# A change to a kernel

A Trainium2 kernel in Tile for eight cores. Each change is traced through the code before it is run; then its result is given, and at the end why.

## The inputs

From the reference program:

~~~python
kernel_name = 'mk_recurrent_d1_jaxref_r4_bee71b'
~~~

The reference program's inputs, by name, type and shape, before any split over the cores:

~~~text
L0_attn_x: bfloat16 [8, 512, 512]
L0_attn_W_in: bfloat16 [2048, 512]
L0_attn_conv_w: bfloat16 [1024, 1, 4]
L0_attn_conv_b: bfloat16 [1024]
L0_attn_W_x: bfloat16 [33, 1024]
L0_attn_A_log: bfloat16 [1024, 16]
L0_attn_dt_bias: bfloat16 [1024]
L0_attn_out_W: bfloat16 [512, 1024]
L0_attn_D: bfloat16 [1024]
L0_ffn_ln1_w: bfloat16 [512]
L0_ffn_ln2_w: bfloat16 [512]
L0_ffn_Wq: bfloat16 [512, 512]
L0_ffn_Wk: bfloat16 [512, 512]
L0_ffn_Wv: bfloat16 [512, 512]
L0_ffn_Wo: bfloat16 [512, 512]
L0_ffn_A: bfloat16 [512, 16]
L0_ffn_B: bfloat16 [16, 2048]
L0_ffn_W_in_base: bfloat16 [2048, 512]
L0_ffn_W_up_base: bfloat16 [2048, 512]
L0_ffn_W_down: bfloat16 [512, 2048]
~~~

## The kernel

This version passes the check below.

~~~python
import contextlib
import concourse.bass as bass
import concourse.tile as tile
from concourse import mybir
F32 = mybir.dt.float32
BF = mybir.dt.bfloat16
OP = mybir.AluOpType
ACT = mybir.ActivationFunctionType
AX = mybir.AxisListType
GROUP = [list(range(8))]
def input_shard_spec():
    return {"L0_attn_x": (("core_a", "core_b", "hbm"), None, None)}
def kernel(tc, ins, outs):
    nc = tc.nc
    out = outs[0]
    x_in = ins["L0_attn_x"]
    PE, DVE, SC, GP, SP = nc.tensor, nc.vector, nc.scalar, nc.gpsimd, nc.sync
    TC = 64
    NCH = 512 // TC
    NSTEP = NCH * 4
    with contextlib.ExitStack() as es:
        cp = es.enter_context(tc.sbuf_pool(name="cp", bufs=1))
        wp = es.enter_context(tc.sbuf_pool(name="wp", bufs=2))
        pmm = es.enter_context(tc.psum_pool(name="pmm", bufs=3))
        parg = es.enter_context(tc.psum_pool(name="parg", bufs=1))
        pyp = es.enter_context(tc.psum_pool(name="pyp", bufs=1))
        es.enter_context(tc.manual_schedule())
        pend = []
        live = [0]
        def pop1():
            n, fn, _ = pend.pop(0)
            fn()
            live[0] -= n
        def mm_tile(shape, dt=F32):
            while live[0] >= 3:
                pop1()
            live[0] += 1
            return pmm.tile(shape, dt, name="mm", tag="mm")
        def after(fn, key=None, n=1):
            pend.append((n, fn, key))
        def need(*keys):
            while any(k in keys for _, _, k in pend):
                pop1()
        def flush():
            while pend:
                pop1()
        late = []
        def half_start():
            todo = late[:]
            late.clear()
            for fn in todo:
                fn()
            flush()
        def t1k(dt=BF, shape=(128, 512)):
            return wp.tile(list(shape), dt, name="t1k", tag="t1k", bufs=4)
        def t1p():
            return wp.tile([128, 512], BF, name="t1p", tag="t1p", bufs=5)
        x_sb = cp.tile([128, 4, 512], BF, name="x_sb")
        xv = x_in[0].rearrange("(tt p) d -> p tt d", p=128)
        SP.dma_start(out=x_sb[:, 0, :], in_=xv[:, 0, :])
        cw = cp.tile([128, 8, 4], BF, name="cw")
        SC.dma_start(out=cw[:], in_=ins["L0_attn_conv_w"][:, 0, :].rearrange("(j p) k -> p j k", p=128))
        winx = cp.tile([128, 4, 1024], BF, name="winx", tag="W0")
        winz = cp.tile([128, 4, 1024], BF, name="winz", tag="W1")
        W_in = ins["L0_attn_W_in"]
        for q in range(2):
            SP.dma_start_transpose(winx[:, :, q * 512:(q + 1) * 512], W_in[q * 512:(q + 1) * 512, :])
        wx_n = cp.tile([33, 1024], BF, name="wx_n", tag="qk")
        SC.dma_start(out=wx_n[:], in_=ins["L0_attn_W_x"][:, :])
        al = wp.tile([128, 8, 16], BF, name="al", bufs=1)
        SC.dma_start(out=al[:], in_=ins["L0_attn_A_log"][:, :].rearrange("(j g) s -> g j s", g=128))
        cbm = cp.tile([128, 1024], BF, name="cbm", tag="w2")
        DVE.memset(cbm[:], 0.0)
        SC.dma_start(out=cbm[0:1, :], in_=ins["L0_attn_conv_b"][:].unsqueeze(0))
        dtb = wp.tile([128, 8], BF, name="dtb", bufs=1)
        SC.dma_start(out=dtb[:], in_=ins["L0_attn_dt_bias"][:].rearrange("(p j) -> p j", p=128))
        dcol = cp.tile([128, 8], BF, name="dcol")
        SP.dma_start(out=x_sb[:, 1:4, :], in_=xv[:, 1:4, :])
        SP.dma_start(out=dcol[:], in_=ins["L0_attn_D"][:].rearrange("(j p) -> p j", p=128))
        ln1 = cp.tile([128, 4], BF, name="ln1")
        ln2 = cp.tile([128, 4], BF, name="ln2")
        SP.dma_start(out=ln1[:], in_=ins["L0_ffn_ln1_w"][:].rearrange("(k p) -> p k", p=128))
        SP.dma_start(out=ln2[:], in_=ins["L0_ffn_ln2_w"][:].rearrange("(k p) -> p k", p=128))
        setup = cp.tile([128, 3, 128], F32, name="setup")
        identf = setup[:, 0, :]
        ident = cp.tile([128, 128], BF, name="ident")
        GP.memset(identf, 1.0)
        GP.affine_select(out=identf, in_=identf, compare_op=OP.is_equal, fill=0.0, base=0,
                         pattern=[[-1, 128]], channel_multiplier=1)
        GP.tensor_copy(ident[:], identf)
        caus = cp.tile([128, 128], BF, name="caus")
        GP.memset(caus[:], 1.0)
        GP.affine_select(out=caus[:], in_=caus[:], compare_op=OP.is_ge, fill=0.0, base=0,
                         pattern=[[1, 128]], channel_multiplier=-1)
        SC.preload_act_table_set("exp_and_others")
        ones = cp.tile([128, 128], BF, name="ones")
        DVE.memset(ones[:], 0.5)
        onesm = setup[:, 1, :]
        DVE.memset(onesm, 1.0 / 1024.0)
        xs = cp.tile([128, 8, 515], BF, name="xs", tag="B1")
        DVE.memset(xs[:, :, 0:3], 0.0)
        abuf = []
        for i in range(2):
            a = cp.tile([128, 32, TC], F32, name=f"abuf{i}")
            DVE.memset(a[:, :, 0:1], 0.0)
            abuf.append(a)
        mlo = cp.tile([128, 1], F32, name="mlo")
        DVE.tensor_reduce(mlo[:], setup[:, 0, 1::32], AX.X, OP.add)
        maskj = cp.tile([128, 8], F32, name="maskj")
        maskh = cp.tile([128, 8], BF, name="maskh")
        DVE.tensor_reduce(maskj[:], identf.rearrange("p (s j) -> p j s", j=8), AX.X, OP.add)
        DVE.tensor_scalar(maskh[:], maskj[:], 0.5, None, OP.mult)
        cmz = [cp.tile([128, 66 * 32], BF, name=f"cmz{i}") for i in range(2)]
        mv = cp.tile([128, 4, 2], F32, name="mv")
        rs = cp.tile([128, 2, 4], F32, name="rs")
        mhalf = cp.tile([128, 2, 4], F32, name="mhalf")
        DVE.memset(mhalf[:], -0.5)
        xnT = cp.tile([128, 4, 512], BF, name="xnT", tag="xnT")
        h1T = cp.tile([128, 4, 512], BF, name="h1T", tag="h1T")
        h2T = cp.tile([128, 4, 512], BF, name="h2T")
        def ln_stats(lo, hi):
            for tt in range(lo, hi):
                st = wp.tile([128, 6], F32, name="st")
                DVE.bn_stats(st[:], x_sb[:, tt, :])
                DVE.bn_aggr(mv[:, tt, :], st[:])
            DVE.tensor_scalar(rs[:, 0, lo:hi], mv[:, lo:hi, 1], 1e-5, None, OP.add)
            DVE.tensor_scalar(rs[:, 1, lo:hi], mv[:, lo:hi, 1], 1.0 + 1e-6, 1e-11, OP.mult, OP.add)
            GP.tensor_tensor(rs[:, :, lo:hi], rs[:, :, lo:hi], mhalf[:, :, lo:hi], OP.pow)
        def xn_tile(tt, w):
            xn = t1k()
            DVE.tensor_scalar(xn[:], x_sb[:, tt, :], mv[:, tt, 0:1], rs[:, w, tt:tt + 1], OP.subtract, OP.mult)
            return xn
        def xnT_tile(tt, xn):
            pt = mm_tile([128, 4, 128], BF)
            for k in range(4):
                PE.transpose(pt[:, k, :], xn[:, k * 128:(k + 1) * 128], ident[:])
            after(lambda: DVE.tensor_copy(xnT[:, :, tt * 128:(tt + 1) * 128], pt[:]), "xnT")
        cdiag = cp.tile([128, 8, 4, 128], BF, name="cdiag", tag="B2")
        cwf = cp.tile([128, 8, 4], F32, name="cwf")
        def cdiag_dve(j):
            for k in range(4):
                DVE.tensor_scalar(cdiag[:, j, k, :], ident[:], cwf[:, j, k:k + 1], None, OP.mult)
        ln_stats(0, 1)
        DVE.tensor_scalar(cwf[:], cw[:], 0.5, None, OP.mult)
        DVE.memset(cmz[0][:], 0.0)
        xn0 = xn_tile(0, 0)
        cdiag_dve(0)
        xnT_tile(0, xn0)
        flush()
        cdiag_dve(1)
        cdiag_dve(2)
        ef = setup[:, 2, :].rearrange("p (s j) -> p s j", j=8)
        SC.activation(ef.rearrange("p s j -> p j s"), al[:], ACT.Exp)
        for j in range(4, 8):
            for k in range(4):
                SC.activation(cdiag[:, j, k, :], ident[:], ACT.Copy, scale=cwf[:, j, k:k + 1])
        SC.preload_act_table_set("silu_and_others")
        efm = setup[:, 2, :]
        e3 = wp.tile([128, 3, 128], BF, name="e3", bufs=1)
        for k in range(2):
            GP.tensor_copy(e3[:, k, :], efm)
        GP.tensor_tensor(e3[:, 2, :], efm, e3[:, 0, :], OP.subtract)
        atr = cp.tile([128, 4, 8, 128], BF, name="atr")
        ad = nc.dram_tensor("a_rows", [3, 128, 128], BF)
        SP.dma_start(out=ad[:, :, :].rearrange("k g m -> g k m"), in_=e3[:])
        for r in range(4):
            SP.dma_start(out=atr[32 * r:32 * r + 3, :, :, :].rearrange("k c q m -> k c (q m)"),
                         in_=ad[:, :, :].rearrange("k (c r q) m -> r k c (q m)", c=4, r=4)[r])
        ddiag = cp.tile([128, 8, 128], BF, name="ddiag")
        dcf = cp.tile([128, 8], F32, name="dcf")
        GP.tensor_copy(dcf[:], dcol[:])
        for j in range(8):
            GP.tensor_scalar(ddiag[:, j, :], ident[:], dcf[:, j:j + 1], 0.5, OP.mult, OP.mult)
        wxT = cp.tile([128, 8, 33], BF, name="wxT")
        wrep = cp.tile([128, 2, 8, 128], BF, name="wrep", tag="na")
        for jh in range(2):
            p = mm_tile([128, 4, 128])
            for j4 in range(4):
                j = jh * 4 + j4
                for k in range(4):
                    PE.matmul(p[:, j4, :], winx[:, k, j * 128:(j + 1) * 128], xnT[:, k, 0:128],
                              start=(k == 0), stop=(k == 3))
            live[0] -= 1
            DVE.tensor_copy(xs[:, jh * 4:jh * 4 + 4, 3:131], p[:])
            if jh == 0:
                cdiag_dve(3)
                pw = mm_tile([128, 8, 34], BF)
                for k in range(8):
                    PE.transpose(pw[:, k, 0:33], wx_n[:, k * 128:(k + 1) * 128], ident[0:33, 0:33])
                DVE.tensor_copy(wxT[:], pw[:, :, 0:33])
                live[0] -= 1
        dts = wp.tile([128, 1], F32, name="dts", bufs=1)
        DVE.tensor_reduce(dts[:], dtb[:], AX.X, OP.add)
        for w in range(2):
            SC.copy(wrep[:, w, :, :].rearrange("p k (s j) -> p k s j", j=8),
                    wxT[:, :, 16 * w:16 * w + 16].unsqueeze(3).to_broadcast([128, 8, 16, 8]))
        dtm = cp.tile([128, 1], F32, name="dtm")
        acol = cp.tile([128, 128], F32, name="acol")
        def dt_consts():
            pm = mm_tile([128, 129])
            PE.matmul(pm[:, 0:1], onesm, dts[:], start=True, stop=True)
            PE.transpose(pm[:, 1:129], efm, identf)
            DVE.tensor_copy(dtm[:], pm[:, 0:1])
            DVE.tensor_scalar(acol[:], pm[:, 1:129], -1.0, None, OP.mult)
            live[0] -= 1
        ln_stats(1, 4)
        xns = [xn_tile(tt, 0) for tt in range(1, 4)]
        scratch = [nc.dram_tensor(f"xsc{c}", [8, 128, TC], BF) for c in range(NCH)]
        sz = cp.tile([128, 8, 512], BF, name="sz")
        st_ = [dict() for _ in range(4)]
        def inproj():
            need("xnT")
            for j in range(8):
                p = mm_tile([128, 384])
                for k in range(4):
                    PE.matmul(p[:], winx[:, k, j * 128:(j + 1) * 128], xnT[:, k, 128:512],
                              start=(k == 0), stop=(k == 3))
                after(lambda j=j, p=p: SC.copy(xs[:, j, 131:515], p[:]), f"xs{j // 4}")
                yield 0.8
        def zproj(lo, hi):
            need("xnT")
            for j in range(lo, hi):
                p = mm_tile([128, 512])
                for k in range(4):
                    PE.matmul(p[:], winz[:, k, j * 128:(j + 1) * 128], xnT[:, k, :],
                              start=(k == 0), stop=(k == 3))
                def c(j=j, p=p):
                    th = t1k()
                    SC.activation(th[:], p[:], ACT.Tanh, scale=0.5)
                    DVE.scalar_tensor_tensor(sz[:, j, :], th[:], 1.0, p[:], OP.add, OP.mult)
                after(c, "sz")
                yield 1.0
        def conv(P):
            xc = cp.tile([128, 8, 128], BF, name=f"xc{P}")
            st_[P]["xc"] = xc
            for jh in range(2):
                need(f"xs{jh}")
                p = mm_tile([128, 4, 128])
                for j4 in range(4):
                    j = jh * 4 + j4
                    for k in range(4):
                        PE.matmul(p[:, j4, :], cdiag[:, j, k, :], xs[:, j, P * 128 + k:P * 128 + k + 128],
                                  start=(k == 0), stop=False)
                    PE.matmul(p[:, j4, :], cbm[:, j * 128:(j + 1) * 128], ones[:], start=False, stop=True)
                def c(jh=jh, p=p):
                    pf = p[:].rearrange("p j t -> p (j t)")
                    xo = xc[:, jh * 4:jh * 4 + 4, :].rearrange("p j t -> p (j t)")
                    if P == 0:
                        SC.activation(xo, pf, ACT.Silu, scale=2.0)
                    else:
                        th = t1k()
                        SC.activation(th[:], pf, ACT.Tanh)
                        DVE.scalar_tensor_tensor(xo, th[:], 1.0, pf, OP.add, OP.mult)
                    if jh == 1:
                        for cc in range(1 if P == 0 else 2):
                            SP.dma_start(out=scratch[P * 2 + cc][:, :, :].rearrange("j g t -> g j t"),
                                         in_=xc[:, :, cc * TC:(cc + 1) * TC])
                after(c, f"xc{P}")
                yield 2.0
        def pqs(Ps):
            for P in Ps:
                need(f"xc{P}")
                xc = st_[P]["xc"]
                pq = mm_tile([128, 3, 128])
                for w in range(3):
                    for k in range(8):
                        lw = wxT[:, k, 32:33].to_broadcast([128, 128]) if w == 0 else wrep[:, w - 1, k, :]
                        PE.matmul(pq[:, w, :], lw, xc[:, k, :], start=(k == 0), stop=(k == 7))
                def c2(P=P, pq=pq, vm=None):
                    dt = wp.tile([128, 128], F32, name="dt")
                    DVE.scalar_tensor_tensor(dt[:], pq[:, 0, :], dtm[:], vm[:], OP.add, OP.max)
                    dh = wp.tile([128, 128], BF, name="dh")
                    DVE.tensor_copy(dh[:], dt[:])
                    rr = cp.tile([128, 128], BF, name=f"rr{P}")
                    DVE.scalar_tensor_tensor(rr[:], dh[:], mlo[:], dt[:], OP.mult, OP.subtract)
                    bdt = cp.tile([128, 128], BF, name=f"bdt{P}")
                    DVE.tensor_tensor(bdt[:], pq[:, 1, :], dt[:], OP.mult)
                    cb = cp.tile([128, 128], BF, name=f"cb{P}")
                    SC.copy(cb[:], pq[:, 2, :])
                    a0 = cp.tile([128, 2, 128], BF, name=f"a0{P}")
                    for cc in range(2):
                        SC.activation(a0[:, cc, :], acol[:], ACT.Exp, scale=dt[:, cc * TC:cc * TC + 1])
                    st_[P].update(rr=rr, bdt=bdt, cb=cb, a0=a0)
                    st_[P][f"done{P}"] = True
                    live[0] -= 1
                def c(P=P, pq=pq, c2=c2):
                    vm = wp.tile([128, 128], F32, name="vm")
                    DVE.tensor_scalar(vm[:], pq[:, 0, :], dtm[:], 30.0, OP.add, OP.min)
                    SC.activation(vm[:], vm[:], ACT.Exp)
                    SC.activation(vm[:], vm[:], ACT.Ln, bias=1.0)
                    late.append(lambda: c2(vm=vm))
                after(c, f"pq{P}", 0)
                yield 1.6
        us, pas, hs = {}, {}, {}
        HALF = "half"
        def uload(n):
            if n >= NSTEP:
                return
            c, pc = divmod(n, 4)
            if f"done{c // 2}" not in st_[c // 2]:
                run_until(c // 2)
            u = wp.tile([128, 32, TC], BF, name="u", bufs=4)
            SP.dma_start(out=u[:].rearrange("p g t -> p (g t)"),
                         in_=scratch[c][:, pc * 32:(pc + 1) * 32, :].rearrange("j g t -> j (g t)")
                         .unsqueeze(0).to_broadcast([16, 8, 32 * TC]))
            us[n] = u
        def umul(n, e, bs=(0, 1)):
            if n >= NSTEP:
                return
            c, pc = divmod(n, 4)
            P, cc = divmod(c, 2)
            u = us[n]
            gs = slice(pc * 32, (pc + 1) * 32)
            for b in bs:
                ub = u[:, b * 16:b * 16 + 16, :]
                e.tensor_tensor(ub, ub, st_[P]["bdt"][:, cc * TC:(cc + 1) * TC].unsqueeze(1)
                                .to_broadcast([128, 16, TC]), OP.mult)
            if c > 0 and 1 in bs:
                tmp = wp.tile([128, 32], F32, name="tmp")
                GP.tensor_tensor(tmp[:], st_[P]["a0"][:, cc, gs], hs[c - 1][:, gs, TC - 1], OP.mult)
                GP.tensor_tensor(u[:, :, 0], u[:, :, 0], tmp[:], OP.add)
        def args(n):
            if n >= NSTEP:
                return
            c, pc = divmod(n, 4)
            P, cc = divmod(c, 2)
            pas[n] = [parg.tile([128, 8, TC], F32, name=f"arg{r}") for r in range(4)]
            for q in range(8):
                for r in range(4):
                    PE.matmul(pas[n][r][:, q, :], atr[32 * r:32 * r + 3, pc, q, :],
                              st_[P]["rr"][32 * r:32 * r + 3, cc * TC:(cc + 1) * TC], start=True, stop=True)
        def exps(n, b):
            if n >= NSTEP:
                return
            a = abuf[n % 2]
            for r in (2 * b, 2 * b + 1):
                SC.activation(a[:, r * 8:r * 8 + 8, 1:TC], pas[n][r][:, :, 1:TC], ACT.Exp)
        def scan(n, b):
            c, pc = divmod(n, 4)
            if c not in hs:
                hs[c] = wp.tile([128, 128, TC], BF, name="h")
            lo = pc * 32 + b * 16
            DVE.tensor_tensor_scan(hs[c][:, lo:lo + 16, :].rearrange("p g t -> p (g t)"),
                                   abuf[n % 2][:, b * 16:b * 16 + 16, :].rearrange("p g t -> p (g t)"),
                                   us[n][:, b * 16:b * 16 + 16, :].rearrange("p g t -> p (g t)"),
                                   0.0, OP.mult, OP.add)
        def cmz_write(c):
            P, cc = divmod(c, 2)
            DVE.tensor_tensor(cmz[c % 2][:, 32:32 + 64 * 32].rearrange("p (t x) -> p t x", x=32)[:, :, 0:8],
                              st_[P]["cb"][:, cc * TC:(cc + 1) * TC].unsqueeze(2).to_broadcast([128, TC, 8]),
                              maskh[:].unsqueeze(1).to_broadcast([128, TC, 8]), OP.mult)
        def ycalc(c):
            P, cc = divmod(c, 2)
            S = st_[P]
            cz = cmz[c % 2]
            tsl = slice(cc * TC, (cc + 1) * TC)
            py = pyp.tile([128, 4, 128], F32, name="py")
            yT = wp.tile([128, 4, 128], BF, name="yT")
            h = hs[c]
            for s in range(4):
                for t4 in range(4):
                    for i in range(4):
                        t = s * 16 + i * 4 + t4
                        o = 32 + 32 * t - 8 * t4
                        PE.matmul(py[32 * i:32 * i + 32, s, :], cz[:, o:o + 32], h[:, :, t],
                                  start=(t4 == 0), stop=(t4 == 3), skip_group_check=True)
            after(lambda: SC.copy(yT[:], py[:]), f"yT{c}", 0)
            yield 1.8
            yield HALF
            need(f"yT{c}")
            p2 = mm_tile([128, TC, 8])
            for s in range(4):
                PE.matmul(p2[:, s * 16:s * 16 + 16, :].rearrange("p t j -> p (t j)"), yT[:, s, :], ident[:],
                          start=True, stop=False, skip_group_check=True)
            for j in range(8):
                PE.matmul(p2[:, :, j], ddiag[:, j, :], S["xc"][:, j, tsl], start=False, stop=True,
                          skip_group_check=True)
            szc = sz[:, :, c * TC:(c + 1) * TC]
            after(lambda: DVE.tensor_tensor(szc, p2[:].rearrange("p t j -> p j t"), szc, OP.mult), f"yg{c}")
            yield 0.7
        g2 = cp.tile([128, 4, 512], BF, name="g2", tag="xnT")
        W = {}
        def outproj(P):
            need(f"yg{2 * P}", f"yg{2 * P + 1}", f"g2{P}")
            p = mm_tile([128, 512])
            for j in range(8):
                PE.matmul(p[:], sz[:, j, P * 128:(P + 1) * 128], W["owT"][:, j, :], start=(j == 0), stop=(j == 7))
            fin = t1k()
            fo = t1k()
            DVE.scalar_tensor_tensor(fin[:], p[:], 0.5, g2[:, P, :], OP.mult, OP.mult)
            live[0] -= 1
            DVE.tensor_tensor(fo[:], fin[:], x_sb[:, P, :], OP.add)
            ev = cp.tile([128, 8, 512], BF, name="ev", tag=("W0", "W1", "B1", "B2")[P])
            with tc.collective(replica_groups=GROUP, shared_outs=[ev[:]], sems=1) as cc:
                (recv,) = cc.sems
                cc.remote_dma_broadcast_einops(ev[:], fo[:], remote_sem=recv, repeat="R p f -> S p R f")
                cc.wait_inc(recv, 16, acquire=[ev[:]])
            SP.dma_start(out=out[:, P * 128:(P + 1) * 128, :].rearrange("r p f -> p r f"), in_=ev[:])
        def load_z():
            for q in range(2):
                SP.dma_start_transpose(winz[:, :, q * 512:(q + 1) * 512], W_in[1024 + q * 512:1536 + q * 512, :])
        def load_qk(w):
            if w == 0:
                W["wqkT"] = cp.tile([128, 2, 4, 512], BF, name="wqkT", tag="C1")
            SP.dma_start_transpose(W["wqkT"][:, w, :, :], ins[("L0_ffn_Wq", "L0_ffn_Wk")[w]][:, :])
        def load_vo():
            W["wvo"] = cp.tile([128, 2, 4, 512], BF, name="wvo", tag="C2")
            SP.dma_start(out=W["wvo"][:, 0, :, :], in_=ins["L0_ffn_Wv"][:, :].rearrange("(k p) d -> p k d", p=128))
            SP.dma_start(out=W["wvo"][:, 1, :, :], in_=ins["L0_ffn_Wo"][:, :].rearrange("(k p) d -> p k d", p=128))
            W["am"] = cp.tile([128, 4, 16], BF, name="am")
            SP.dma_start(out=W["am"][:], in_=ins["L0_ffn_A"][:, :].rearrange("(k p) r -> p k r", p=128))
        def htrans():
            xh = xn_tile(0, 1)
            for tt in range(4):
                nxt = xn_tile(tt + 1, 1) if tt < 3 else None
                if tt % 2 == 0:
                    yield HALF
                pt = mm_tile([128, 4, 128], BF)
                for k in range(4):
                    PE.transpose(pt[:, k, :], xh[:, k * 128:(k + 1) * 128], ident[:])
                xh = nxt
                def c(tt=tt, pt=pt):
                    sl = slice(tt * 128, (tt + 1) * 128)
                    DVE.tensor_tensor(h1T[:, :, sl], pt[:], ln1[:].unsqueeze(2).to_broadcast([128, 4, 128]), OP.mult)
                    DVE.tensor_tensor(h2T[:, :, sl], pt[:], ln2[:].unsqueeze(2).to_broadcast([128, 4, 128]), OP.mult)
                after(c, "hT")
                yield 1.2
        w2 = cp.tile([128, 4, 256], BF, name="w2", tag="w2x")
        vw = cp.tile([128, 4, 16, 17], BF, name="vw")
        woa = wp.tile([128, 4, 4, 16], BF, name="woa", bufs=1)
        qk = [None]
        def qkproj(w):
            need("hT")
            if qk[0] is None:
                qk[0] = cp.tile([128, 2, 4, 512], BF, name="qk", tag="qk")
            for m in range(4):
                p = mm_tile([128, 512])
                for k in range(4):
                    PE.matmul(p[:], W["wqkT"][:, w, k, m * 128:(m + 1) * 128], h1T[:, k, :],
                              start=(k == 0), stop=(k == 3))
                after(lambda m=m, p=p: SC.copy(qk[0][:, w, m, :], p[:]), "qk")
                yield 1.0
        def woa_stage():
            wvo, am = W["wvo"], W["am"]
            pw = mm_tile([128, 4, 16])
            for e in range(4):
                for o in range(4):
                    PE.matmul(pw[:, e, :], wvo[:, 1, o, e * 128:(e + 1) * 128], am[:, o, :],
                              start=(o == 0), stop=(o == 3))
            GP.memset(woa[:], 0.0)
            GP.memset(vw[:, :, :, 16:17], 1.0)
            def c():
                for i in range(4):
                    SC.copy(woa[32 * i:32 * i + 32, :, i, :], pw[32 * i:32 * i + 32, :, :])
            after(c, "woa")
            yield 0.7
        def w2_stage():
            need("woa")
            for d in range(4):
                p = mm_tile([128, 4, 64])
                for e in range(4):
                    PE.matmul(p[:, e, :], W["wvo"][:, 0, e, d * 128:(d + 1) * 128],
                              woa[:, e, :, :].rearrange("p h r -> p (h r)"), start=True, stop=True)
                after(lambda d=d, p=p: SC.copy(w2[:, d, :], p[:].rearrange("p e m -> p (e m)")), "w2")
                yield 0.3
        def vw_stage():
            need("w2", "hT")
            for tt in range(4):
                p = mm_tile([128, 256])
                for k in range(4):
                    PE.matmul(p[:], h1T[:, k, tt * 128:(tt + 1) * 128], w2[:, k, :], start=(k == 0), stop=(k == 3))
                after(lambda tt=tt, p=p: SC.copy(vw[:, tt, :, 0:16], p[:].rearrange("p (h r) -> p h r", r=16)), "vw")
                yield 0.6
        scale = 1.0 / (32.0 ** 0.5)
        na_ = [None]
        def scores(i, mp, pts):
            need("qk")
            rows = slice(32 * i, 32 * i + 32)
            for kt in range(4):
                n = 512 - 128 * kt
                per = 2 if n <= 256 else 1
                for m0 in range(0, 2, per):
                    p = mm_tile([128, per, n])
                    for q in range(per):
                        m = mp * 2 + m0 + q
                        PE.matmul(p[:, q, :], qk[0][rows, 1, m, kt * 128:(kt + 1) * 128],
                                  qk[0][rows, 0, m, kt * 128:512], start=True, stop=True)
                    after(lambda p=p, m0=m0, per=per, kt=kt, n=n: SC.activation(
                        pts[:, m0:m0 + per, kt, 0:n], p[:], ACT.Exp, scale=scale), ("pt", i, mp))
                    yield 0.55
            after(lambda: DVE.tensor_tensor(
                pts[:, :, :, 0:128], pts[:, :, :, 0:128],
                caus[:].unsqueeze(1).unsqueeze(1).to_broadcast([128, 2, 4, 128]), OP.mult), ("pt", i, mp), 0)
        def pv(i, mp, pts):
            need(("pt", i, mp), "vw")
            if na_[0] is None:
                na_[0] = cp.tile([128, 4, 16, 17], F32, name="na", tag="na")
            na = na_[0]
            p = mm_tile([128, 4, 2, 17])
            for qt in range(4):
                for m in range(2):
                    for kt in range(qt + 1):
                        o = (qt - kt) * 128
                        PE.matmul(p[:, qt, m, :], pts[:, m, kt, o:o + 128], vw[:, kt, (mp * 2 + m) * 4 + i, :],
                                  start=(kt == 0), stop=(kt == qt))
            def c():
                for m in range(2):
                    DVE.tensor_copy(na[:, :, (mp * 2 + m) * 4 + i, :], p[:, :, m, :])
            after(c, "na")
            yield 1.2
        def attn_scores():
            prev = None
            for g in range(8):
                i, mp = divmod(g, 2)
                pts = cp.tile([128, 2, 4, 512], BF, name="pts", tag="C2" if g % 2 else "C1")
                yield from scores(i, mp, pts)
                if prev is not None:
                    yield from pv(*prev)
                prev = (i, mp, pts)
            yield from pv(*prev)
        rec = cp.tile([128, 4, 16], F32, name="rec")
        at = cp.tile([128, 4, 16], F32, name="at")
        md = cp.tile([128, 4, 16], BF, name="md")
        hac = cp.tile([128, 4, 16], F32, name="hac")
        mdT = cp.tile([128, 512], BF, name="mdT")
        def attn_end1():
            need("na", "hT")
            na = na_[0]
            am = W["am"]
            ha = mm_tile([128, 4, 16])
            for tt in range(4):
                for k in range(4):
                    PE.matmul(ha[:, tt, :], h2T[:, k, tt * 128:(tt + 1) * 128], am[:, k, :],
                              start=(k == 0), stop=(k == 3))
            after(lambda: SC.copy(hac[:], ha[:]), "hac")
            DVE.reciprocal(rec[:], na[:, :, :, 16])
            yield HALF
            tmps = []
            for tt in range(4):
                tmp = t1k(F32, (128, 16, 16))
                GP.tensor_tensor(tmp[:], na[:, tt, :, 0:16], rec[:, tt, :].unsqueeze(2).to_broadcast([128, 16, 16]), OP.mult)
                tmps.append(tmp)
            GP.memset(mdT[:], 0.0)
            yield HALF
            for tt in range(4):
                DVE.tensor_reduce(at[:, tt, :], tmps[tt][:].rearrange("p h r -> p r h"), AX.X, OP.add)
            SC.activation(at[:], at[:], ACT.Tanh)
            yield HALF
            need("hac")
            DVE.scalar_tensor_tensor(md[:], at[:], 0.1, hac[:], OP.mult, OP.mult)
            yield HALF
            pt = mm_tile([16, 512], BF)
            for tt in range(4):
                PE.transpose(pt[:, tt * 128:(tt + 1) * 128], md[:, tt, :], ident[:])
            after(lambda: SC.copy(mdT[0:16, :], pt[:]), "mdT")
            W["mdT"] = True
            yield 0.4
        hm = [None, None]
        def load_gu(fg):
            w = cp.tile([128, 2, 4, 512], BF, name="wgu", tag=("W0", "W1")[fg % 2])
            SP.dma_start_transpose(w[:, 0, :, :], ins["L0_ffn_W_in_base"][fg * 512:(fg + 1) * 512, :])
            SP.dma_start_transpose(w[:, 1, :, :], ins["L0_ffn_W_up_base"][fg * 512:(fg + 1) * 512, :])
            W["gu", fg] = w
        def load_bm():
            bm = cp.tile([128, 2048], BF, name="bm", tag="h1T")
            GP.memset(bm[:], 0.0)
            SP.dma_start(out=bm[0:16, :], in_=ins["L0_ffn_B"][:, :])
            W["bm"] = bm
        def load_wd(hf):
            w = cp.tile([128, 8, 512], BF, name="wd", tag=("C1", "C2")[hf])
            SP.dma_start_transpose(w[:], ins["L0_ffn_W_down"][:, hf * 1024:(hf + 1) * 1024])
            W["wd", hf] = w
        def load_ow():
            W["owT"] = cp.tile([128, 8, 512], BF, name="owT", tag="qk")
            SP.dma_start_transpose(W["owT"][:], ins["L0_attn_out_W"][:, :])
        def ffn_f(f):
            fg, f4 = divmod(f, 4)
            fs = slice(f4 * 128, (f4 + 1) * 128)
            wgu = W["gu", fg]
            if hm[f // 8] is None:
                hm[f // 8] = cp.tile([128, 8, 512], BF, name="hm", tag=("B1", "B2")[f // 8])
            up = t1p()
            pu = mm_tile([128, 512])
            for k in range(4):
                PE.matmul(pu[:], wgu[:, 1, k, fs], h2T[:, k, :], start=(k == 0), stop=(k == 3))
            after(lambda: SC.mul(up[:], pu[:], 0.5))
            yield 1.0
            need("mdT")
            pg = mm_tile([128, 512])
            for k in range(4):
                PE.matmul(pg[:], wgu[:, 0, k, fs], h2T[:, k, :], start=(k == 0), stop=False)
            PE.matmul(pg[:], W["bm"][:, f * 128:(f + 1) * 128], mdT[:], start=False, stop=True)
            def c():
                th = t1k()
                SC.activation(th[:], pg[:], ACT.Tanh, scale=0.5)
                gt = t1p()
                DVE.scalar_tensor_tensor(gt[:], th[:], 1.0, pg[:], OP.add, OP.mult)
                GP.tensor_tensor(hm[f // 8][:, f % 8, :], up[:], gt[:], OP.mult)
            after(c, "hm")
            yield 1.2
        def down(tt):
            need("hm")
            p = mm_tile([128, 512])
            for f in range(16):
                PE.matmul(p[:], hm[f // 8][:, f % 8, tt * 128:(tt + 1) * 128], W["wd", f // 8][:, f % 8, :],
                          start=(f == 0), stop=(f == 15))
                if f == 7:
                    yield 2.0
            def c():
                v = t1k()
                xn = xn_tile(tt, 0)
                DVE.tensor_tensor(v[:], p[:], xn[:], OP.add)
                th = t1k()
                SC.activation(th[:], v[:], ACT.Tanh, scale=0.5)
                DVE.scalar_tensor_tensor(g2[:, tt, :], th[:], 1.0, v[:], OP.add, OP.mult)
            after(c, f"g2{tt}")
            yield 2.0
        def call(fn, *a):
            fn(*a)
            yield 0.0
        def mark(P):
            need(f"pq{P}")
            st_[P][f"done{P}"] = True
            yield 0.0
        def background():
            yield from inproj()
            yield from conv(1)
            yield HALF
            yield from pqs([1])
            yield from zproj(0, 8)
            W["z"] = True
            yield from htrans()
            yield from conv(2)
            yield from woa_stage()
            yield from conv(3)
            yield from qkproj(0)
            yield from pqs([2, 3])
            yield from call(load_gu, 0)
            yield from w2_stage()
            yield from qkproj(1)
            yield from call(load_gu, 1)
            yield from vw_stage()
            yield from attn_scores()
            yield from call(load_bm)
            yield from attn_end1()
            yield from call(load_wd, 0)
            yield from call(load_wd, 1)
            yield from call(load_ow)
            for f in range(16):
                if f in (6, 10):
                    yield from call(load_gu, f // 4 + 1)
                yield from ffn_f(f)
            for tt in range(4):
                yield from down(tt)
                if tt < 3:
                    W["g2", tt] = True
        bg = background()
        fg = []
        debt = [0.0]
        def step1():
            src = fg[0] if fg and "z" in W else bg
            try:
                return next(src)
            except StopIteration:
                if fg and src is fg[0]:
                    fg.pop(0)
                    return 0.0
                return None
        def pull(b):
            debt[0] = min(debt[0] + b, b)
            while debt[0] > 0 and live[0] < 3:
                cst = step1()
                if cst is None:
                    return
                if cst == HALF:
                    return
                debt[0] -= cst
        def run_until(P):
            while f"done{P}" not in st_[P]:
                if f"xc{P}" and late:
                    half_start()
                    continue
                next(bg)
        for _ in conv(0):
            pass
        flush()
        SC.preload_act_table_set("natural_log_exp_and_others")
        st_[0]["done0"] = True
        for n in range(3):
            uload(n)
        SP.dma_start(out=scratch[1][:, :, :].rearrange("j g t -> g j t"), in_=st_[0]["xc"][:, :, TC:2 * TC])
        dt_consts()
        for _ in pqs([0]):
            pass
        for tt in range(1, 4):
            xnT_tile(tt, xns[tt - 1])
        flush()
        half_start()
        DVE.memset(cmz[1][:], 0.0)
        args(0)
        exps(0, 0)
        exps(0, 1)
        args(1)
        umul(0, DVE)
        BUD = 2.5
        extra = {0: load_z, 1: lambda: load_qk(0), 2: lambda: load_qk(1), 3: load_vo}
        for n in range(NSTEP):
            scan(n, 0)
            exps(n + 1, 0)
            if n == 0:
                umul(1, DVE)
            half_start()
            exps(n + 1, 1)
            umul(n + 2, GP, (0,))
            uload(n + 3)
            if n in extra:
                extra[n]()
            pull(BUD)
            scan(n, 1)
            if n % 4 == 3:
                cmz_write(n // 4)
            half_start()
            args(n + 2)
            umul(n + 2, GP, (1,))
            if n % 4 == 0 and n > 0:
                fg.append(ycalc(n // 4 - 1))
            pull(BUD)
        fg.append(ycalc(NCH - 1))
        P = 0
        while True:
            r = step1()
            while P < 3 and ("g2", P) in W:
                outproj(P)
                P += 1
            if r is None:
                break
            if r == HALF:
                half_start()
        flush()
        outproj(3)
~~~

## The check

Each version is built for the chip and then run in the instruction-level simulator with its race detector on. The run must end, and the outputs must be finite and agree with the reference within bounds. A version can fail by a data race, a semaphore race, a deadlock, NaN or inf, wrong values, a read of memory that it has not written, or a refusal by the build. The simulator fills memory that was never written with NaN and refuses most reads of bytes that still belong to an earlier tile. Tile gives a tile its slot at its first write; tiles of one tag take their slots in the order in which the code first writes them, while other ready work may be reordered; a deadlock over slots is found when the kernel is built.

## Change 1, to the kernel above

~~~diff
--- before.py
+++ after.py
@@ -28,7 +28,7 @@
         pend = []
         live = [0]
         def pop1():
-            n, fn, _ = pend.pop(0)
+            n, fn, _, _ = pend.pop(0)
             fn()
             live[0] -= n
         def mm_tile(shape, dt=F32):
@@ -36,10 +36,10 @@
                 pop1()
             live[0] += 1
             return pmm.tile(shape, dt, name="mm", tag="mm")
-        def after(fn, key=None, n=1):
-            pend.append((n, fn, key))
+        def after(fn, key=None, n=1, act=False):
+            pend.append((n, fn, key, act))
         def need(*keys):
-            while any(k in keys for _, _, k in pend):
+            while any(k in keys for _, _, k, _ in pend):
                 pop1()
         def flush():
             while pend:
@@ -215,7 +215,7 @@
                 for k in range(4):
                     PE.matmul(p[:], winx[:, k, j * 128:(j + 1) * 128], xnT[:, k, 128:512],
                               start=(k == 0), stop=(k == 3))
-                after(lambda j=j, p=p: SC.copy(xs[:, j, 131:515], p[:]), f"xs{j // 4}")
+                after(lambda j=j, p=p: SC.copy(xs[:, j, 131:515], p[:]), f"xs{j // 4}", act=True)
                 yield 0.8
         def zproj(lo, hi):
             need("xnT")
@@ -364,10 +364,12 @@
                         o = 32 + 32 * t - 8 * t4
                         PE.matmul(py[32 * i:32 * i + 32, s, :], cz[:, o:o + 32], h[:, :, t],
                                   start=(t4 == 0), stop=(t4 == 3), skip_group_check=True)
-            after(lambda: SC.copy(yT[:], py[:]), f"yT{c}", 0)
+            after(lambda: SC.copy(yT[:], py[:]), f"yT{c}", 0, act=True)
             yield 1.8
             yield HALF
-            need(f"yT{c}")
+            while "z" not in W:
+                yield HALF
+            need(f"yT{c}", "sz")
             p2 = mm_tile([128, TC, 8])
             for s in range(4):
                 PE.matmul(p2[:, s * 16:s * 16 + 16, :].rearrange("p t j -> p (t j)"), yT[:, s, :], ident[:],
@@ -438,7 +440,7 @@
                 for k in range(4):
                     PE.matmul(p[:], W["wqkT"][:, w, k, m * 128:(m + 1) * 128], h1T[:, k, :],
                               start=(k == 0), stop=(k == 3))
-                after(lambda m=m, p=p: SC.copy(qk[0][:, w, m, :], p[:]), "qk")
+                after(lambda m=m, p=p: SC.copy(qk[0][:, w, m, :], p[:]), "qk", act=True)
                 yield 1.0
         def woa_stage():
             wvo, am = W["wvo"], W["am"]
@@ -452,7 +454,7 @@
             def c():
                 for i in range(4):
                     SC.copy(woa[32 * i:32 * i + 32, :, i, :], pw[32 * i:32 * i + 32, :, :])
-            after(c, "woa")
+            after(c, "woa", act=True)
             yield 0.7
         def w2_stage():
             need("woa")
@@ -461,7 +463,7 @@
                 for e in range(4):
                     PE.matmul(p[:, e, :], W["wvo"][:, 0, e, d * 128:(d + 1) * 128],
                               woa[:, e, :, :].rearrange("p h r -> p (h r)"), start=True, stop=True)
-                after(lambda d=d, p=p: SC.copy(w2[:, d, :], p[:].rearrange("p e m -> p (e m)")), "w2")
+                after(lambda d=d, p=p: SC.copy(w2[:, d, :], p[:].rearrange("p e m -> p (e m)")), "w2", act=True)
                 yield 0.3
         def vw_stage():
             need("w2", "hT")
@@ -469,7 +471,7 @@
                 p = mm_tile([128, 256])
                 for k in range(4):
                     PE.matmul(p[:], h1T[:, k, tt * 128:(tt + 1) * 128], w2[:, k, :], start=(k == 0), stop=(k == 3))
-                after(lambda tt=tt, p=p: SC.copy(vw[:, tt, :, 0:16], p[:].rearrange("p (h r) -> p h r", r=16)), "vw")
+                after(lambda tt=tt, p=p: SC.copy(vw[:, tt, :, 0:16], p[:].rearrange("p (h r) -> p h r", r=16)), "vw", act=True)
                 yield 0.6
         scale = 1.0 / (32.0 ** 0.5)
         na_ = [None]
@@ -486,7 +488,7 @@
                         PE.matmul(p[:, q, :], qk[0][rows, 1, m, kt * 128:(kt + 1) * 128],
                                   qk[0][rows, 0, m, kt * 128:512], start=True, stop=True)
                     after(lambda p=p, m0=m0, per=per, kt=kt, n=n: SC.activation(
-                        pts[:, m0:m0 + per, kt, 0:n], p[:], ACT.Exp, scale=scale), ("pt", i, mp))
+                        pts[:, m0:m0 + per, kt, 0:n], p[:], ACT.Exp, scale=scale), ("pt", i, mp), act=True)
                     yield 0.55
             after(lambda: DVE.tensor_tensor(
                 pts[:, :, :, 0:128], pts[:, :, :, 0:128],
@@ -532,7 +534,7 @@
                 for k in range(4):
                     PE.matmul(ha[:, tt, :], h2T[:, k, tt * 128:(tt + 1) * 128], am[:, k, :],
                               start=(k == 0), stop=(k == 3))
-            after(lambda: SC.copy(hac[:], ha[:]), "hac")
+            after(lambda: SC.copy(hac[:], ha[:]), "hac", act=True)
             DVE.reciprocal(rec[:], na[:, :, :, 16])
             yield HALF
             tmps = []
@@ -552,15 +554,17 @@
             pt = mm_tile([16, 512], BF)
             for tt in range(4):
                 PE.transpose(pt[:, tt * 128:(tt + 1) * 128], md[:, tt, :], ident[:])
-            after(lambda: SC.copy(mdT[0:16, :], pt[:]), "mdT")
+            after(lambda: SC.copy(mdT[0:16, :], pt[:]), "mdT", act=True)
             W["mdT"] = True
             yield 0.4
         hm = [None, None]
-        def load_gu(fg):
-            w = cp.tile([128, 2, 4, 512], BF, name="wgu", tag=("W0", "W1")[fg % 2])
-            SP.dma_start_transpose(w[:, 0, :, :], ins["L0_ffn_W_in_base"][fg * 512:(fg + 1) * 512, :])
-            SP.dma_start_transpose(w[:, 1, :, :], ins["L0_ffn_W_up_base"][fg * 512:(fg + 1) * 512, :])
-            W["gu", fg] = w
+        def load_w(which, hf):
+            w = cp.tile([128, 4, 1024], BF, name="wgu", tag=("W0", "W1")[hf])
+            nm = ("L0_ffn_W_in_base", "L0_ffn_W_up_base")[which]
+            for q in range(2):
+                SP.dma_start_transpose(w[:, :, q * 512:(q + 1) * 512],
+                                       ins[nm][hf * 1024 + q * 512:hf * 1024 + (q + 1) * 512, :])
+            W[which, hf] = w
         def load_bm():
             bm = cp.tile([128, 2048], BF, name="bm", tag="h1T")
             GP.memset(bm[:], 0.0)
@@ -573,29 +577,30 @@
         def load_ow():
             W["owT"] = cp.tile([128, 8, 512], BF, name="owT", tag="qk")
             SP.dma_start_transpose(W["owT"][:], ins["L0_attn_out_W"][:, :])
-        def ffn_f(f):
-            fg, f4 = divmod(f, 4)
-            fs = slice(f4 * 128, (f4 + 1) * 128)
-            wgu = W["gu", fg]
+        def up_f(f):
+            need("hT")
             if hm[f // 8] is None:
                 hm[f // 8] = cp.tile([128, 8, 512], BF, name="hm", tag=("B1", "B2")[f // 8])
-            up = t1p()
+            fs = slice((f % 8) * 128, (f % 8 + 1) * 128)
             pu = mm_tile([128, 512])
             for k in range(4):
-                PE.matmul(pu[:], wgu[:, 1, k, fs], h2T[:, k, :], start=(k == 0), stop=(k == 3))
-            after(lambda: SC.mul(up[:], pu[:], 0.5))
+                PE.matmul(pu[:], W[1, f // 8][:, k, fs], h2T[:, k, :], start=(k == 0), stop=(k == 3))
+            after(lambda: SC.mul(hm[f // 8][:, f % 8, :], pu[:], 0.5), act=True)
             yield 1.0
+        def gate_f(f):
             need("mdT")
+            fs = slice((f % 8) * 128, (f % 8 + 1) * 128)
             pg = mm_tile([128, 512])
             for k in range(4):
-                PE.matmul(pg[:], wgu[:, 0, k, fs], h2T[:, k, :], start=(k == 0), stop=False)
+                PE.matmul(pg[:], W[0, f // 8][:, k, fs], h2T[:, k, :], start=(k == 0), stop=False)
             PE.matmul(pg[:], W["bm"][:, f * 128:(f + 1) * 128], mdT[:], start=False, stop=True)
             def c():
                 th = t1k()
                 SC.activation(th[:], pg[:], ACT.Tanh, scale=0.5)
                 gt = t1p()
                 DVE.scalar_tensor_tensor(gt[:], th[:], 1.0, pg[:], OP.add, OP.mult)
-                GP.tensor_tensor(hm[f // 8][:, f % 8, :], up[:], gt[:], OP.mult)
+                hf = hm[f // 8][:, f % 8, :]
+                GP.tensor_tensor(hf, hf, gt[:], OP.mult)
             after(c, "hm")
             yield 1.2
         def down(tt):
@@ -622,23 +627,23 @@
             need(f"pq{P}")
             st_[P][f"done{P}"] = True
             yield 0.0
-        def background():
+        def halves(k):
+            for _ in range(k):
+                yield HALF
+        def main_stream():
             yield from inproj()
             yield from conv(1)
             yield HALF
             yield from pqs([1])
-            yield from zproj(0, 8)
-            W["z"] = True
             yield from htrans()
             yield from conv(2)
             yield from woa_stage()
             yield from conv(3)
+            W["hmfree"] = True
             yield from qkproj(0)
             yield from pqs([2, 3])
-            yield from call(load_gu, 0)
             yield from w2_stage()
             yield from qkproj(1)
-            yield from call(load_gu, 1)
             yield from vw_stage()
             yield from attn_scores()
             yield from call(load_bm)
@@ -647,40 +652,62 @@
             yield from call(load_wd, 1)
             yield from call(load_ow)
             for f in range(16):
-                if f in (6, 10):
-                    yield from call(load_gu, f // 4 + 1)
-                yield from ffn_f(f)
+                while (0, f // 8) not in W:
+                    yield HALF
+                yield from gate_f(f)
             for tt in range(4):
                 yield from down(tt)
-                if tt < 3:
-                    W["g2", tt] = True
-        bg = background()
-        fg = []
+                W["g2", tt] = True
+        def fill_stream():
+            yield from halves(4)
+            yield from zproj(0, 8)
+            W["z"] = True
+            yield from call(load_w, 1, 0)
+            yield from halves(2)
+            yield from call(load_w, 1, 1)
+            while "hmfree" not in W:
+                yield HALF
+            yield from halves(3)
+            for f in range(16):
+                yield from up_f(f)
+                if f == 9:
+                    yield from call(load_w, 0, 0)
+            yield from halves(2)
+            yield from call(load_w, 0, 1)
+        y_streams = []
+        main, fill = main_stream(), fill_stream()
+        dead = set()
         debt = [0.0]
-        def step1():
-            src = fg[0] if fg and "z" in W else bg
-            try:
-                return next(src)
-            except StopIteration:
-                if fg and src is fg[0]:
-                    fg.pop(0)
-                    return 0.0
-                return None
         def pull(b):
             debt[0] = min(debt[0] + b, b)
-            while debt[0] > 0 and live[0] < 3:
-                cst = step1()
-                if cst is None:
+            blocked = set()
+            while debt[0] > 0:
+                src = next((g for g in y_streams + [main, fill] if id(g) not in dead and id(g) not in blocked), None)
+                if src is None:
                     return
+                if live[0] >= 3:
+                    if pend and pend[0][3]:
+                        pop1()
+                        continue
+                    return
+                try:
+                    cst = next(src)
+                except StopIteration:
+                    dead.add(id(src))
+                    keep.append(src)
+                    continue
                 if cst == HALF:
+                    blocked.add(id(src))
+                else:
+                    debt[0] -= cst
+        keep = []
+        def run_until(P):
+            for _ in range(40):
+                if f"done{P}" in st_[P]:
                     return
-                debt[0] -= cst
-        def run_until(P):
-            while f"done{P}" not in st_[P]:
-                if f"xc{P}" and late:
-                    half_start()
-                    continue
-                next(bg)
+                half_start()
+                pull(5.0)
+            raise RuntimeError("prep not reached")
         for _ in conv(0):
             pass
         flush()
@@ -703,6 +730,7 @@
         args(1)
         umul(0, DVE)
         BUD = 2.5
+        P_out = [0]
         extra = {0: load_z, 1: lambda: load_qk(0), 2: lambda: load_qk(1), 3: load_vo}
         for n in range(NSTEP):
             scan(n, 0)
@@ -723,18 +751,20 @@
             args(n + 2)
             umul(n + 2, GP, (1,))
             if n % 4 == 0 and n > 0:
-                fg.append(ycalc(n // 4 - 1))
+                y_streams.append(ycalc(n // 4 - 1))
             pull(BUD)
-        fg.append(ycalc(NCH - 1))
-        P = 0
-        while True:
-            r = step1()
-            while P < 3 and ("g2", P) in W:
-                outproj(P)
-                P += 1
-            if r is None:
-                break
-            if r == HALF:
-                half_start()
+            if n >= 29 and P_out[0] < 3 and ("g2", P_out[0]) in W:
+                outproj(P_out[0])
+                P_out[0] += 1
+        y_streams.append(ycalc(NCH - 1))
+        while any(id(g) not in dead for g in y_streams + [main, fill]):
+            half_start()
+            pull(4.0)
+            if P_out[0] < 3 and ("g2", P_out[0]) in W:
+                outproj(P_out[0])
+                P_out[0] += 1
+        while P_out[0] < 3:
+            outproj(P_out[0])
+            P_out[0] += 1
         flush()
         outproj(3)
~~~

### Trace

1. The hunks in order, without judgement.
 a. `pend` entries gain a fourth field `act`; `pop1`, `after` and `need` follow it.
 b. `act=True` goes on the `xs`, `yT`, `qk`, `woa`, `w2`, `vw`, `pt`, `hac`, `mdT` and `up` callbacks. Their tiles are `mm` (3 PSUM slots) and `py` (1 slot).
 c. `ycalc` now emits its first part at once, then loops on `while "z" not in W: yield HALF`. It touches `py`, `yT` (pool `wp`, bufs=2), `p2` and `sz`.
 d. `load_gu` becomes `load_w(which, hf)`, `[128, 4, 1024]` on tags W0/W1.
 e. `ffn_f` is split into `up_f` (writes `hm`, tags B1/B2) and `gate_f` (in-place multiply on GpSimd).
 f. `background` is split into `main_stream` and `fill_stream`; `zproj` moves to `fill_stream`. `pull`, `run_until` and the tail are rewritten.

2. Hunk a. Is every tuple shape consistent? `pop1` unpacks `n, fn, _, _`, `need` unpacks `_, _, k, _`, and `pull` reads `pend[0][3]`. All appends go through `after`. FIFO order is kept, since every early pop takes entry 0. This closes.

3. Hunk d, sizes. The old `wgu` was 2·4·512·2 = 8192 bytes per partition; the new one is 4·1024·2 = 8192. The space is unchanged. `up` no longer needs a `t1p` tile.

4. Hunk d, ownership. W0 held `winx`, last read in `inproj`. `fill` can be stepped only when `main` is blocked or dead, because `next(g for g in y_streams + [main, fill] ...)` tries `main` first. The first `HALF` of `main` comes after `conv(1)`, so `inproj` is already emitted. `load_w(1, 1)` follows all of `zproj`. `load_w(0, 0)` follows `up_f(9)`, past the eight readers of W[1,0]. `load_w(0, 1)` follows `up_f(15)`. This closes.

5. Hunk e. Can `gate_f(f)` use `hm` before `up_f(f)` fills it? `gate_f` for f < 8 waits for key (0,0), set after `up_f(9)`; f ≥ 8 waits for (0,1), set after all of them. The `SC.mul` callbacks stand earlier in the FIFO than the gate callbacks. B1 is taken after `W["hmfree"]`, set once `conv(3)` has read `xs` and `cdiag`. The operands are all SBUF for GpSimd. This closes.

6. The tail: `outproj(2)` puts `ev` on B1 while `down(3)` reads `hm[0]`. `W["g2", 2] = True` is set in the same `next` that runs `down(3)` through f = 7 to its yield, so the eight reads of `hm[0]` are emitted first. This closes.

7. Who advances `fill`, and when? After a `HALF`, a stream sits in `blocked` for that `pull` only. `fill` begins with `halves(4)`, so it needs four pulls in which `main` is blocked before the first `zproj` step can be taken. The live-limit branch does `return` and does not fall through to `fill`. The `HALF`s of `main` early on are one after `conv(1)` and two in `htrans` (tt = 0 and 2). `conv`, `woa_stage`, `qkproj`, `pqs`, `w2_stage`, `vw_stage` and `attn_scores` yield none. The next is in `attn_end1`.

8. First trips by hand, BUD 2.5, in pulls p1 and p2 of each n.
 n=0: p1 runs 4 `inproj` steps (debt -0.7), p2 runs 3 (-0.6).
 n=1: p1 runs `inproj` 8 and `conv(1)` jh 0 (-0.9); p2 runs jh 1 (-0.4).
 n=2: p1 meets main `HALF`, then fill `HALF` number 1; p2 runs `pqs([1])`, meets the `htrans` `HALF`, then fill number 2.
 n=3: p1 runs two transpose steps, meets `HALF`, then fill number 3; p2 runs tt 2 and 3 and starts `conv(2)`.
 From here `main` does not block. `fill` has used three of its four `HALF`s and `zproj` has emitted nothing. The count does not depend on exact costs, since only three main `HALF`s exist before `attn_end1`.

9. When does `attn_end1` begin? `conv(3)` ends around n=5. What remains is `qkproj` 4.0, `pqs` 3.2, `w2_stage` 1.2, `qkproj` 4.0, `vw_stage` 2.4, then eight groups of six score steps at 0.55 (3.3) plus `pv` 1.2, which is 36.0. The total is 50.8. Each n grants at most 5.0, and `ycalc` takes 1.8 of some. The first further main `HALF` thus falls at n=16 or later. `run_until` adds budget only if `done` is missing; `done1` is set in the `half_start` of n=3 and `pqs([2, 3])` runs near n=7, before `uload(16)` at n=13, so it adds nothing. `W["z"]` is therefore absent through at least n=16.

10. What does `ycalc` do meanwhile? The streams are appended at n=4, 8 and 12, before p2. Each one's first part runs in that pull: `SC.copy(yT[:], py[:])` is queued, and the stream then spins on `"z" not in W`. The reader of `yT` is `PE.matmul(... yT[:, s, :], ident[:] ...)`, emitted after that loop.
 n=4: yT0 takes slot 1 of 2. n=8: yT1 takes slot 2. n=12: yT2 needs a third slot, and its copy is emitted by `half_start` at n=13 at the latest.
 Does `py` with one slot stop earlier? No: its reader is the copy itself, emitted promptly.

11. Can yT2's copy wait safely for the release of yT0? The release is the PE matmul of `ycalc(0)` part two, which is emitted only after `zproj`, at n=17 or so. Ahead of it in the PE queue stand the `args` matmuls for later steps, which write the one-slot `parg` tiles and need `exps` to release the previous contents. Those `exps` are emitted on ScalarE after the copy of yT2. The Trainium skill's PSUM page gives ScalarE a strict FIFO queue and says matmuls complete in program order. The cycle is: copy yT2 → PE read of yT0 → earlier PE `args` → ScalarE `exps` → copy yT2. It does not open.

12. Did the passing code hold this bound? There `zproj(0, 8)` came right after `pqs([1])`, and `fg` ran one `ycalc` to its end, so yT0 was read before yT2 was written. The new code has several suspended `ycalc` streams and a starved `fill`, so nothing bounds them at two.

13. Weighing. The pool tags, the `hm` reuse and the operand rules close. The deadlock over `yT` slots follows on every schedule from the fixed order of emission, and is met before any value is produced from `sz`. The forecast is a deadlock, probably found at the build as a slot cycle.

Verdict before the run: it deadlocks (chance of passing: 4 in 100).

### Result

The version deadlocked.

~~~text
concourse.bass_interp.DeadlockException: Deadlock detected!
Tile yT_1906 (needed by I-1976, InstTensorCopy from kernel.py::367) is waiting for a slot of tag 'yT' (without tag= or offset=, a tile's tag is its name) of pool 'wp' (bufs=2); all of that tag's slots are held by yT_1488, yT_978.
Tile mm_1987 (needed by I-1988, InstMatmult from kernel.py::488) is waiting for a slot of tag 'mm' (without tag= or offset=, a tile's tag is its name) of pool 'pmm' (bufs=3); all of that tag's slots are held by mm_1971, mm_1983, mm_1985.
Tile u_2175 (needed by I-2176, InstDMACopy from kernel.py::303) is waiting for a slot of tag 'u' (without tag= or offset=, a tile's tag is its name) of pool 'wp' (bufs=4); all of that tag's slots are held by u_1726, u_1826, u_1981, u_2078.
If the tiles on a line above must be live at the same time, raise bufs= for their tag or give some of them another tag.
Core 0, ins I-1977, InstActivation from kernel.py::490 deadlocked waiting for instruction I-1976, InstTensorCopy from kernel.py::367 to start in instruction I-1977
Core 0, ins I-1978, InstActivation from kernel.py::337 deadlocked waiting for instruction I-1977, InstActivation from kernel.py::490 to start in instruction I-1978
Core 0, ins I-1979, InstActivation from kernel.py::337 deadlocked waiting for instruction I-1978, InstActivation from kernel.py::337 to start in instruction I-1979
Core 0, ins I-1989, InstMatmult from kernel.py::488 deadlocked waiting for instruction I-1988, InstMatmult from kernel.py::488 to start in instruction I-1989
Core 0, ins I-1990, InstActivation from kernel.py::490 deadlocked waiting for instruction I-1979, InstActivation from kernel.py::337 to start in instruction I-1990
Core 0, ins I-1992, InstMatmult from kernel.py::488 deadlocked waiting for instruction I-1989, InstMatmult from kernel.py::488 to start in instruction I-1992
Core 0, ins I-1994, InstActivation from kernel.py::490 deadlocked waiting for instruction I-1990, InstAc
~~~

## Trying a fix

Steps 7, 10 and 11 found it: yT_1906 waits on yT_1488 and yT_978 because starved `fill` leaves "z" unset. `main_stream` must wait for "z" early enough for `zproj`; moving `ycalc`'s wait ahead of its first part would only hold the two `h` slots.

~~~diff
--- before.py
+++ after.py
@@ -637,4 +637,6 @@
             yield from pqs([1])
             yield from htrans()
+            while "z" not in W:
+                yield HALF
             yield from conv(2)
             yield from woa_stage()
~~~

After `htrans`, `main` blocks in every pull until `fill` has spent its fourth `HALF` and emitted `zproj`, around n=6 and well before yT2 at n=12. Then each `ycalc` finishes before two more begin. New risk: `conv(2)` and `pqs([2, 3])` come later, but still about n=10 against `uload(16)` at n=13, and `run_until` covers a shortfall. The later `HALF` waits each let `fill` advance. A hidden fault in the split feed-forward or tail remains possible. Chance of passing: 86 in 100.

The patched version passed the check.

The run confirms that making `main_stream` wait for "z" after `htrans` removes the deadlock, and that nothing behind it fails the check; the patched version was not run on a chip. The tick estimates for `zproj` and `pqs([2, 3])` were not printed. The patch cures the fault. It gives up interleaving `zproj` with later main work. It does not end the starving of `fill`: once "z" is set, `fill` can spend only one of its next two `HALF`s in that pull, and `main` does not block again before `attn_end1`. So `load_w(1, 1)` and all of `up_f` are still emitted after `attn_scores`. By reading alone, the same wait could stand directly after `pqs([1])`; that version was not run.

## Why change 1 failed

The deciding rule comes from `bufs=2` and from the rule on slots in the check: the third write waits for the last reader of the first `yT` tile, so that reader must not itself wait for the third write, whether through data, through a slot or through the order of an engine's queue. Here it stood on the PE queue behind matmuls whose slots are freed by ScalarE instructions that come after the third write. In the passing kernel `zproj(0, 8)` followed `pqs([1])` directly, and `step1` ran only `fg[0]`, once `"z" in W`.

On a chip. The build stops while the instructions are being ordered, so no program exists and nothing reaches a chip.

The trace in hindsight. Steps 7 to 11 decided it. The message confirms the tag, the slot count and the blocked copy; the tick at which `z` would have been set is not run. The PE stop that the message prints comes from another tag than the one step 11 names: I-1988, a matmul of `scores`, waits for an `mm` slot, and activations of `scores` stand on ScalarE behind the blocked copy I-1976. The path of step 11 through `args` and `exps` holds as well, since the two `exps` activations I-1978 and I-1979 also stand behind that copy. False: step 8 at n=3, "p1 runs two transpose steps, meets `HALF`, then fill number 3; p2 runs tt 2 and 3". The tile of `pqs([1])` counts in `live` until `c2` runs in the second `half_start` of n=3, so after the two transposes `live[0]` is 3, the head of `pend` is an `hT` callback without `act`, and p1 returns before the `HALF`. Main's third `HALF` and fill's third then come in p2, and tt 2 and 3 move to n=4. The figures for n=0 to n=2 hold. The conclusion needs only the three `HALF`s. In the patched version tt 2 and 3 come before the new wait, so that shift leaves the repair intact.

To carry over. When one instruction stream is split into cooperative generators with a priority order, count how often the preferred one yields before the flag that others spin on is set, and compare the tiles that suspended generators hold with `bufs` of their tag.
